# A change to a kernel

A Trainium2 kernel in raw Bass. Each change is traced through the code before it is run; then its result is given, and at the end why.

## The kernel

This version passes the check below. Parts that the changes do not touch are left out, as marked.

~~~python
from contextlib import ExitStack
import concourse.bass as bass
from concourse import mybir
F32 = mybir.dt.float32
F32R = mybir.dt.float32r
I32 = mybir.dt.int32
ALU = mybir.AluOpType
ACT = mybir.ActivationFunctionType
AXX = mybir.AxisListType.X
P = 128
EPS = 1e-5
LOG_EPS = 1e-8
NEG = -1e30
CUT = -3e38
SLOPE = 0.2
I, F, G, O = range(4)
def sync_names(nc, ctx, names):
    return {n: ctx.enter_context(nc.semaphore(n)) for n in names.split()}
def four_layers(nc, x_in, adj, adjT, Wg0, bg0, Wg1, bg1, WihT, WhhT, bihT, bhhT, WqkvT, Wo, W2, bias2,
                WlvT, a_col, WoutT, src_row, src_col, dst_row, dst_col, out):
    B = x_in.shape[0]
    T = C = P
    SKIPS = WihT.shape[1] // (4 * P)
    HEADS = a_col.shape[1]
    DH = C // HEADS
    E = src_row.shape[1]
    EC = E // P
    NB = 16
    TURNS = B // NB
    with ExitStack() as ctx:
        def sb(name, shape, dt=F32):
            return ctx.enter_context(nc.sbuf_tensor(name, shape, dt))
        passed = ctx.enter_context(nc.semaphore("passed"))
        def wait_apart(eng, sem, value):
            eng.wait_ge(sem, value)
            eng.sem_inc(passed, 1)
        def scope():
            stack = ctx.enter_context(ExitStack())
            return stack, lambda name, shape, dt=F32: stack.enter_context(nc.sbuf_tensor(name, shape, dt))
        x = sb("x", [P, B, C])
        ps = ctx.enter_context(nc.psum_tensor("ps", [P, 8, 512], F32))
        ident = sb("ident", [P, P])
# ... lines 43 to 54 left out
        w_lv = sb("w_lv", [P, 2, P])
        w_out = sb("w_out", [P, P])
        a_blk = sb("a_blk", [P, HEADS])
        iota_p = sb("iota_p", [P, EC])
        hot_s = sb("hot_s", [P, E])
        hot_d = sb("hot_d", [P, E])
        hot_sd = sb("hot_sd", [P, E])
        hot_sT = sb("hot_sT", [P, EC, P])
        hot_dT = sb("hot_dT", [P, EC, P])
        same = sb("same", [P, EC, E])
        cut_f = sb("cut_f", [P, E])
        cut_b = sb("cut_b", [P, E])
        log_a = sb("log_a", [P, EC])
        half = sb("half", [P, NB])
        stats = sb("stats", [P, NB, 6])
        mv = sb("mv", [P, NB, 2])
        rstd = sb("rstd", [P, NB])
        hn = sb("hn", [P, NB, C])
# ... lines 73 to 75 left out
        part, tmp = scope()
# ... lines 77 to 98 left out
        S = sync_names(nc, ctx, "ld_x0 ld_x ld_w made pool_link dve_link act_link pe_link")
        with nc.Block() as block:
            @block.sync
            def _(sp):
                sp.dma_start(x[:, 0:NB, :], x_in[0:NB].rearrange("b t c -> t b c")).then_inc(S["ld_x0"], 16)
                for dst, s in ((w_g[:, 0], Wg0), (w_g[:, 1], Wg1), (w_raw[:, 0], WihT),
                               (w_raw[:, 1], WhhT), (b_ih[:], bihT), (b_hh[:], bhhT),
# ... lines 106 to 120 left out
            def _(pool):
                n = [0]
                def link(ins):
                    n[0] += 1
                    ins.then_inc(S["pool_link"], 1)
                    pool.wait_ge(S["pool_link"], n[0])
# ... lines 127 to 146 left out
                link(nc.gpsimd.affine_select(out=a_blk[:], in_=a_blk[:], compare_op=ALU.is_ge, fill=0.0,
                                             base=DH - 1, pattern=[[DH, HEADS]], channel_multiplier=-1))
                nc.gpsimd.memset(log_a[:], 0.0).then_inc(S["made"], 1)
            @block.vector
            def _(dve):
                n = [0]
                def link(ins):
                    n[0] += 1
                    ins.then_inc(S["dve_link"], 1)
                    dve.wait_ge(S["dve_link"], n[0])
# ... lines 157 to 185 left out
                link(nc.vector.tensor_tensor(hot_sd[:], hot_s[:], hot_d[:], ALU.add))
# ... lines 187 to 199 left out
                link(nc.vector.tensor_reduce(rank[:], picked[:], AXX, ALU.add))
                nc.vector.tensor_scalar(rank[:], rank[:], LOG_EPS, None, ALU.add).then_inc(S["made"], 1)
            @block.scalar
            def _(act):
                act.wait_ge(S["made"], 4)
                nc.scalar.activation(log_a[:], rank[:], ACT.Ln).then_inc(S["act_link"], 1)
            @block.tensor
            def _(pe):
# ... lines 208 to 225 left out
        part.close()
        def norm_stats(b0, k, n, done, slot=0):
            for j in range(k, k + n):
                nc.vector.bn_stats(stats[:, slot + j],
                                   x[:, bass.ds(b0 + j, 1), :].rearrange("p a c -> p (a c)")).then_inc(done, 1)
        def norm_aggr(k, n, done):
            for j in range(k, k + n):
                nc.vector.bn_aggr(mv[:, j], stats[:, j]).then_inc(done, 1)
        def norm_apply(b0, k, n, done, slot=0):
            for j in range(k, k + n):
                nc.vector.tensor_scalar(hn[:, slot + j], x[:, bass.ds(b0 + j, 1), :].rearrange("p a c -> p (a c)"),
                                        mv[:, slot + j, 0:1], rstd[:, slot + j:slot + j + 1], ALU.subtract,
                                        ALU.mult).then_inc(done, 1)
        GB = NB // 2
        CH = GB * T // 512
        CB = 512 // T
        hT = tmp0("hT", [P, 2, GB, T])
        u = tmp0("u", [P, 2, GB, C])
        H = tmp0("H", [P, 2, GB, T])
# ... lines 245 to 257 left out
        NS = len(steps)
# ... lines 259 to 261 left out
        TG, TP = gates_before[NS], parts_before[NS]
        TRANSPOSE, U0, A0, U1, A1, STEP = range(6)
        OUT = STEP + NS
        ITEMS = OUT + 1
        BEHIND = 1
        def interleave(engine, item):
            def turn(i, first, last):
                for n in range(ITEMS):
                    item(i, 0, n, not last, not first)
                    if n >= BEHIND:
                        item(i, 1, n - BEHIND, not last, not first)
                    elif not first:
                        item(i - 1, 1, n - BEHIND + ITEMS, True, True)
# ... lines 275 to 280 left out
        def at(buf, p, j, b0, nb, w):
            return buf[:, b0:b0 + nb, j:j + p * (w - 1) + 1:p]
        inner = [not st[2] for st in steps[:-1]]
        def lo_sem(g, k):
            return sa(g, "a_lo" if inner[k] else "a_lo_end")
        def lo_count(i, k):
            kinds = [z == inner[k] for z in inner]
            return i * sum(kinds) + sum(kinds[:k + 1])
        def flat(buf, nb, w):
            return buf[:, 0:nb * w].rearrange("p (b w) -> p b w", b=nb)
# ... lines 291 to 296 left out
        A = [sync_names(nc, ctx, " ".join(f"{n}{g}" for n in
# ... lines 298 to 300 left out
        def sa(g, name):
            return A[g][f"{name}{g}"]
# ... lines 303 to 504 left out
        part, tmp = scope()
        W1 = 4
        QB = NB // W1
# ... lines 508 to 515 left out
        S = sync_names(nc, ctx, "b_stats b_aggr b_var b_rstd b_aff b_hn b_hTp b_hT b_qp b_q b_sp b_s b_max b_e b_pTp "
                                "b_pT b_yp b_y b_op b_inv b_o")
        def bank(g, k):
            return ps[:, 2 * g + k]
        def by4(ap, n=QB):
            return ap.rearrange("p (b t) -> p b t", b=n)
        with nc.Block() as block:
            @block.gpsimd
            def _(pool):
                with pool.Fori(0, TURNS) as i:
                    wait_apart(pool, S["b_aggr"], i * NB + NB)
                    nc.gpsimd.tensor_scalar(rstd[:], mv[:, :, 1], EPS, None, ALU.add).then_inc(S["b_var"], 1)
                    pool.wait_ge(S["b_var"], i + 1)
                    nc.gpsimd.tensor_tensor(rstd[:], rstd[:], half[:], ALU.pow).then_inc(S["b_rstd"], 1)
                    for g in range(W1):
                        wait_apart(pool, S["b_aff"], i * NB + (g + 1) * QB)
                        nc.gpsimd.tensor_scalar(hn[:, g * QB:(g + 1) * QB], hn[:, g * QB:(g + 1) * QB], 0.0, None,
                                                ALU.max).then_inc(S["b_hn"], 1)
            @block.vector
            def _(dve):
                def norm(i, g):
                    norm_stats(i * NB, g * QB, QB, S["b_stats"])
                    wait_apart(dve, S["b_stats"], i * NB + (g + 1) * QB)
                    norm_aggr(g * QB, QB, S["b_aggr"])
# ... lines 540 to 634 left out
        part, tmp = scope()
# ... lines 636 to 638 left out
        S = sync_names(nc, ctx, "c_stats c_aggr c_var c_rstd c_aff c_hn c_xb c_zp c_z0 c_z12 c_op c_o")
        with nc.Block() as block:
            @block.gpsimd
            def _(pool):
                def turn(i, first):
                    wait_apart(pool, S["c_aggr"], i * NB + NB)
                    nc.gpsimd.tensor_scalar(rstd[:], mv[:, :, 1], EPS, None, ALU.add).then_inc(S["c_var"], 1)
                    pool.wait_ge(S["c_var"], i + 1)
                    nc.gpsimd.tensor_tensor(rstd[:], rstd[:], half[:], ALU.pow).then_inc(S["c_rstd"], 1)
                    for g in range(W1):
                        wait_apart(pool, S["c_aff"], i * NB + (g + 1) * QB)
                        nc.gpsimd.tensor_scalar(hn[:, g * QB:(g + 1) * QB], hn[:, g * QB:(g + 1) * QB], 0.0, None,
                                                ALU.max).then_inc(S["c_hn"], 1)
                    for g in range(W1):
                        if not first:
                            pool.wait_ge(S["c_o"], i * W1 - W1 + g + 1)
                        nc.gpsimd.tensor_tensor(xb[:, g * QB:(g + 1) * QB], x[:, bass.ds(i * NB + g * QB, QB), :],
                                                bias2_bc[:].unsqueeze(1).to_broadcast([P, QB, C]),
                                                ALU.add).then_inc(S["c_xb"], 1)
                turn(0, True)
                with pool.Fori(1, TURNS) as i:
                    turn(i, False)
# ... lines 661 to 690 left out
            @block.scalar
            def _(act):
                with act.Fori(0, TURNS) as i:
                    for g in range(W1):
                        act.wait_ge(S["c_zp"], i * W1 + g + 1)
                        nc.scalar.activation(z12[:, g].rearrange("p b k t -> p (b k t)").rearrange(
                            "p (a n) -> p a n", a=2), ps[:, 4 * (g % 2) + 1:4 * (g % 2) + 3],
                                             ACT.Copy).then_inc(S["c_z12"], 1)
            @block.tensor
            def _(pe):
                def turn(i, first):
                    for h in range(2):
                        for g in (2 * h, 2 * h + 1):
# ... lines 704 to 731 left out
        part, tmp = scope()
        SB = P // HEADS
        SUPER = B // SB
        NG = SB // QB
        xq = tmp("xq", [P, 2, QB, C])
        xv = tmp("xv", [P, SB, C])
        rl = tmp("rl", [P, 2, 2, 512])
        lr = tmp("lr", [P, 2, QB, E])
        hT3 = tmp("hT3", [P, 2, QB, T])
        lg = tmp("lg", [P, EC, P])
        lgT = tmp("lgT", [P, E])
        fwd = tmp("fwd", [P, E])
        bwd = tmp("bwd", [P, E])
        expT = tmp("expT", [P, E])
        ex = tmp("ex", [P, EC, P])
        att = tmp("att", [P, EC, P])
        va = tmp("va", [P, 2, EC, QB, C])
        y3 = tmp("y3", [P, 2, QB, T])
        S = sync_names(nc, ctx, "d_stats d_aggr d_var d_rstd d_aff d_hn d_hTp d_hT d_xp d_xq d_xv d_zp d_rl d_lr d_lgp d_lg "
                                "d_lgTp d_lgT d_fb d_m d_sub d_exp d_exTp d_ex d_denp d_att d_vp d_va d_yp d_y "
                                "d_op d_o d_st")
        LGB = 7
        with nc.Block() as block:
            @block.gpsimd
            def _(pool):
                with pool.Fori(0, B // NB) as i:
                    wait_apart(pool, S["d_aggr"], i * NB + NB)
                    nc.gpsimd.tensor_scalar(rstd[:], mv[:, :, 1], EPS, None, ALU.add).then_inc(S["d_var"], 1)
                    pool.wait_ge(S["d_var"], i + 1)
                    nc.gpsimd.tensor_tensor(rstd[:], rstd[:], half[:], ALU.pow).then_inc(S["d_rstd"], 1)
            @block.sync
            def _(sp):
                with sp.Fori(0, B // QB) as i:
                    sp.wait_ge(S["d_o"], i + 1)
                    sp.dma_start(out[bass.ds(i * QB, QB)].rearrange("b t c -> t b c"),
                                 x[:, bass.ds(i * QB, QB), :]).then_inc(S["d_st"], 16)
                sp.wait_ge(S["d_st"], 16 * (B // QB))
            @block.vector
            def _(dve):
                with dve.Fori(0, SUPER) as s:
                    for n in range(0, NG, 2):
                        if n % 4 == 0:
                            i = s * (SB // NB) + n // 4
                            norm_stats(i * NB, 0, NB, S["d_stats"])
                            wait_apart(dve, S["d_stats"], i * NB + NB)
                            norm_aggr(0, NB, S["d_aggr"])
                            dve.wait_ge(S["d_rstd"], i + 1)
                            norm_apply(i * NB, 0, NB, S["d_hn"])
                        for g in range(2):
                            dve.wait_ge(S["d_xp"], s * NG + n + g + 1)
                            nc.vector.tensor_copy(xv[:, (n + g) * QB:(n + g + 1) * QB],
                                                  by4(ps[:, 3 * g + 2])).then_inc(S["d_xv"], 1)
                        for g in range(2):
                            for k in range(2):
                                dve.wait_ge(S["d_rl"], (s * NG + n + g) * 2 + k + 1)
                                nc.vector.scalar_tensor_tensor(
                                    lr[:, g, 2 * k:2 * k + 2].rearrange("p b e -> p (b e)"), ps[:, 3 * g + k], SLOPE,
                                    rl[:, g, k], ALU.mult, ALU.add).then_inc(S["d_lr"], 1)
                    dve.wait_ge(S["d_lgp"], s * NG + NG)
                    for c in range(EC):
                        nc.vector.tensor_scalar(lg[:, c], ps[:, LGB, c * P:(c + 1) * P], log_a[:, c:c + 1], None,
                                                ALU.add).then_inc(S["d_lg"], 1)
                    dve.wait_ge(S["d_lgTp"], s + 1)
                    nc.vector.tensor_copy(lgT[:], ps[:, 0, 0:E]).then_inc(S["d_lgT"], 1)
                    dve.wait_ge(S["d_lgT"], s + 1)
                    nc.vector.tensor_tensor_scan(fwd[:], cut_f[:], lgT[:], 0.0, ALU.add, ALU.max).then_inc(S["d_fb"], 1)
                    nc.vector.tensor_tensor_scan(bwd[:, ::-1], cut_b[:, ::-1], lgT[:, ::-1], 0.0, ALU.add,
                                                 ALU.max).then_inc(S["d_fb"], 1)
                    dve.wait_ge(S["d_fb"], 2 * s + 2)
                    nc.vector.tensor_tensor(fwd[:], fwd[:], bwd[:], ALU.max).then_inc(S["d_m"], 1)
                    dve.wait_ge(S["d_m"], s + 1)
                    nc.vector.tensor_tensor(bwd[:], lgT[:], fwd[:], ALU.subtract).then_inc(S["d_sub"], 1)
                    dve.wait_ge(S["d_exTp"], s + 1)
                    nc.vector.tensor_copy(ex[:].rearrange("p c n -> p (c n)"), ps[:, 1, 0:E]).then_inc(S["d_ex"], 1)
                    dve.wait_ge(S["d_denp"], s + 1)
                    nc.vector.reciprocal(att[:].rearrange("p c n -> p (c n)"), ps[:, 2, 0:E]).then_inc(S["d_ex"], 1)
                    dve.wait_ge(S["d_ex"], 2 * s + 2)
                    nc.vector.tensor_tensor(att[:], att[:], ex[:], ALU.mult).then_inc(S["d_att"], 1)
                    dve.wait_ge(S["d_att"], s + 1)
                    for n in range(NG):
                        g = n % 2
                        for c in range(EC):
                            dve.wait_ge(S["d_vp"], (s * NG + n) * EC + c + 1)
                            nc.vector.tensor_tensor(
                                va[:, g, c].rearrange("p b (h d) -> p (b h) d", h=HEADS),
                                ps[:, 3 * g + c].rearrange("p (n d) -> p n d", d=DH),
                                att[:, c, n * QB * HEADS:(n + 1) * QB * HEADS].unsqueeze(2).to_broadcast(
                                    [P, QB * HEADS, DH]), ALU.mult).then_inc(S["d_va"], 1)
                        if n > 0:
                            m = n - 1
                            dve.wait_ge(S["d_op"], s * NG + m + 1)
                            xs = x[:, bass.ds(s * SB + m * QB, QB), :]
                            nc.vector.tensor_tensor(xs, xs, by4(ps[:, 3 * (m % 2) + 2]), ALU.add).then_inc(S["d_o"], 1)
                    dve.wait_ge(S["d_op"], s * NG + NG)
                    xs = x[:, bass.ds(s * SB + (NG - 1) * QB, QB), :]
                    nc.vector.tensor_tensor(xs, xs, by4(ps[:, 3 * ((NG - 1) % 2) + 2]), ALU.add).then_inc(S["d_o"], 1)
            @block.scalar
            def _(act):
                with act.Fori(0, SUPER) as s:
                    for n in range(0, NG, 2):
                        for g in range(2):
                            act.wait_ge(S["d_hTp"], s * NG + n + g + 1)
                            nc.scalar.activation(hT3[:, g], by4(ps[:, 3 * g]), ACT.Relu).then_inc(S["d_hT"], 1)
                        for g in range(2):
                            act.wait_ge(S["d_xp"], s * NG + n + g + 1)
                            nc.scalar.activation(xq[:, g], by4(ps[:, 3 * g + 1]), ACT.Copy).then_inc(S["d_xq"], 1)
                        for g in range(2):
                            for k in range(2):
                                act.wait_ge(S["d_zp"], (s * NG + n + g) * 2 + k + 1)
                                nc.scalar.activation(rl[:, g, k], ps[:, 3 * g + k], ACT.Relu,
                                                     scale=1.0 - SLOPE).then_inc(S["d_rl"], 1)
                    act.wait_ge(S["d_sub"], s + 1)
                    nc.scalar.activation(expT[:], bwd[:], ACT.Exp).then_inc(S["d_exp"], 1)
                    for n in range(NG):
                        g = n % 2
                        act.wait_ge(S["d_yp"], s * NG + n + 1)
                        nc.scalar.activation(y3[:, g], by4(ps[:, 6]), ACT.Copy).then_inc(S["d_y"], 1)
            @block.tensor
            def _(pe):
                def turn(s, first):
                    for h in range(NG // 2):
                        ns = (2 * h, 2 * h + 1)
                        for n in ns:
                            g = n % 2
                            if h > 0:
                                pe.wait_ge(S["d_lr"], (s * NG + n - 1) * 2)
                            elif not first:
                                pe.wait_ge(S["d_o"], s * NG - 2 + g + 1)
                            pe.wait_ge(S["d_hn"], (s * NG + n + 1) * QB)
                            for b in range(QB):
                                ins = nc.tensor.transpose(ps[:, 3 * g, b * T:(b + 1) * T], hn[:, (n % 4) * QB + b],
                                                          ident[:])
                            ins.then_inc(S["d_hTp"], 1)
                        for n in ns:
                            g = n % 2
                            pe.wait_ge(S["d_hT"], s * NG + n + 1)
                            for k in range(2):
                                for b in range(QB):
                                    ins = nc.tensor.matmul(ps[:, 3 * g + 1 + k, b * C:(b + 1) * C], hT3[:, g, b],
                                                           w_lv[:, k], start=True, stop=True)
                            ins.then_inc(S["d_xp"], 1)
                        for n in ns:
                            g = n % 2
                            pe.wait_ge(S["d_xq"], s * NG + n + 1)
                            pe.wait_ge(S["d_xv"], s * NG + n + 1)
                            for k in range(2):
                                for b in range(2):
                                    ins = nc.tensor.matmul(ps[:, 3 * g + k, b * E:(b + 1) * E], xq[:, g, 2 * k + b],
                                                           hot_sd[:], start=True, stop=True)
                                ins.then_inc(S["d_zp"], 1)
                        for n in ns:
                            g = n % 2
                            pe.wait_ge(S["d_lr"], (s * NG + n + 1) * 2)
                            for b in range(QB):
                                for c in range(EC):
                                    col = c * P + (n * QB + b) * HEADS
                                    ins = nc.tensor.matmul(ps[:, LGB, col:col + HEADS],
                                                           lr[:, g, b, c * P:(c + 1) * P], a_blk[:],
                                                           start=True, stop=True)
                            ins.then_inc(S["d_lgp"], 1)
                    pe.wait_ge(S["d_lg"], s * EC + EC)
                    for c in range(EC):
                        ins = nc.tensor.transpose(ps[:, 0, c * P:(c + 1) * P], lg[:, c], ident[:])
                    ins.then_inc(S["d_lgTp"], 1)
                    pe.wait_ge(S["d_exp"], s + 1)
                    for c in range(EC):
                        ins = nc.tensor.transpose(ps[:, 1, c * P:(c + 1) * P], expT[:, c * P:(c + 1) * P], ident[:])
                    ins.then_inc(S["d_exTp"], 1)
                    pe.wait_ge(S["d_ex"], 2 * s + 1)
                    for c in range(EC):
                        for k in range(EC):
                            ins = nc.tensor.matmul(ps[:, 2, c * P:(c + 1) * P], same[:, k, c * P:(c + 1) * P], ex[:, k],
                                                   start=(k == 0), stop=(k == EC - 1))
                    ins.then_inc(S["d_denp"], 1)
                    pe.wait_ge(S["d_att"], s + 1)
                    for n in range(NG + 1):
                        if n < NG:
                            g = n % 2
                            if n >= 2:
                                pe.wait_ge(S["d_va"], (s * NG + n - 1) * EC)
                            for c in range(EC):
                                nc.tensor.matmul(ps[:, 3 * g + c], hot_d[:, c * P:(c + 1) * P],
                                                 xv[:, n * QB:(n + 1) * QB].rearrange("p b c -> p (b c)"),
                                                 start=True, stop=True).then_inc(S["d_vp"], 1)
                        if n > 0:
                            m = n - 1
                            g = m % 2
                            pe.wait_ge(S["d_va"], (s * NG + m + 1) * EC)
                            if m > 0:
                                pe.wait_ge(S["d_y"], s * NG + m)
                            for b in range(QB):
                                for c in range(EC):
                                    ins = nc.tensor.matmul(ps[:, 6, b * T:(b + 1) * T], va[:, g, c, b], hot_sT[:, c],
                                                           start=(c == 0), stop=(c == EC - 1))
                            ins.then_inc(S["d_yp"], 1)
                            pe.wait_ge(S["d_y"], s * NG + m + 1)
                            if m >= 2:
                                pe.wait_ge(S["d_o"], s * NG + m - 1)
                            for b in range(QB):
                                ins = nc.tensor.matmul(ps[:, 3 * g + 2, b * C:(b + 1) * C], y3[:, g, b], w_out[:],
                                                       start=True, stop=True)
                            ins.then_inc(S["d_op"], 1)
                turn(0, True)
                with pe.Fori(1, SUPER) as s:
                    turn(s, False)
def kernel(x, adj, L0_gnn_Wg0, L0_gnn_bg0, L0_gnn_Wg1, L0_gnn_bg1, L0_gnn_Wih, L0_gnn_Whh, L0_gnn_bih, L0_gnn_bhh,
# ... lines 938 to 942 left out
    def lay(a):
        return np.ascontiguousarray(a)
# ... lines 945 to 962 left out
    for name, a in laid.items():
        a = lay(a)
        arrays[f"in_{name}"] = a
        args[name] = nc.dram_tensor(f"in_{name}", a.shape, mybir.dt.from_np(a.dtype), kind="ExternalInput").ap()
    out = nc.dram_tensor("out", x.shape, F32, kind="ExternalOutput").ap()
# ... lines 968 to 970 left out
~~~

## The check

Each version is built for the chip and then run in the instruction-level simulator with its race detector on. The run must end, and the outputs must be finite and agree with the reference within bounds. A version can fail by a data race, a semaphore race, a deadlock, NaN or inf, wrong values, a read of memory that it has not written, or a refusal by the build. The simulator fills memory that was never written with NaN and refuses most reads of bytes that still belong to an earlier tile.

## Change 1, to the kernel above

~~~diff
--- before.py
+++ after.py
@@ -57,8 +57,8 @@
         a_blk = sb("a_blk", [P, HEADS])
         iota_p = sb("iota_p", [P, EC])
         hot_s = sb("hot_s", [P, E])
-        hot_d = sb("hot_d", [P, E])
-        hot_sd = sb("hot_sd", [P, E])
+        hot_d = sb("hot_d", [P, E], F32R)
+        hot_sd = sb("hot_sd", [P, E], F32R)
         hot_sT = sb("hot_sT", [P, EC, P])
         hot_dT = sb("hot_dT", [P, EC, P])
         same = sb("same", [P, EC, E])
@@ -183,7 +183,7 @@
                 link(nc.vector.tensor_copy(w_vo[:], ps[:, 3, P:2 * P]))
                 link(nc.vector.tensor_scalar(hot_s[:], srt[:, 0], iota_p[:, 0:1], None, ALU.is_equal))
                 link(nc.vector.tensor_scalar(hot_d[:], srt[:, 1], iota_p[:, 0:1], None, ALU.is_equal))
-                link(nc.vector.tensor_tensor(hot_sd[:], hot_s[:], hot_d[:], ALU.add))
+                link(nc.vector.tensor_tensor(hot_sd[:], hot_s[:], hot_d[:].bitcast(F32), ALU.add))
                 nc.vector.memset(is_less[:], 0.0).then_inc(S["made"], 1)
                 for c in range(EC):
                     link(nc.vector.tensor_scalar(hot_sT[:, c], iota_e[:, 0:P], srt_col[:, c, 0:1], None, ALU.is_equal))
@@ -730,210 +730,272 @@
                     turn(i, False)
         part.close()
         part, tmp = scope()
-        SB = P // HEADS
-        SUPER = B // SB
-        NG = SB // QB
-        xq = tmp("xq", [P, 2, QB, C])
-        xv = tmp("xv", [P, SB, C])
-        rl = tmp("rl", [P, 2, 2, 512])
-        lr = tmp("lr", [P, 2, QB, E])
-        hT3 = tmp("hT3", [P, 2, QB, T])
-        lg = tmp("lg", [P, EC, P])
-        lgT = tmp("lgT", [P, E])
-        fwd = tmp("fwd", [P, E])
-        bwd = tmp("bwd", [P, E])
-        expT = tmp("expT", [P, E])
-        ex = tmp("ex", [P, EC, P])
-        att = tmp("att", [P, EC, P])
-        va = tmp("va", [P, 2, EC, QB, C])
-        y3 = tmp("y3", [P, 2, QB, T])
-        S = sync_names(nc, ctx, "d_stats d_aggr d_var d_rstd d_aff d_hn d_hTp d_hT d_xp d_xq d_xv d_zp d_rl d_lr d_lgp d_lg "
-                                "d_lgTp d_lgT d_fb d_m d_sub d_exp d_exTp d_ex d_denp d_att d_vp d_va d_yp d_y "
-                                "d_op d_o d_st")
-        LGB = 7
+        NG = B // QB
+        GH = QB * HEADS
+        BH = B * HEADS // P
+        xv = tmp("xv", [P, B, C])
+        hT3 = tmp("hT3", [P, QB, T])
+        xq_hi = tmp("xq_hi", [P, QB, C], F32R)
+        xq_lo = tmp("xq_lo", [P, QB, C], F32R)
+        rl = tmp("rl", [P, 2, 512])
+        lr = tmp("lr", [P, QB, E])
+        lg = tmp("lg", [P, EC, B * HEADS])
+        S = sync_names(nc, ctx, "d_stats d_aggr d_var d_rstd d_hn d_hTp d_hT d_xp d_xqh d_xql d_xv d_zp d_rl d_lr "
+                                "d_lgp d_lg")
         with nc.Block() as block:
+            def steps_of(engine, step):
+                step(0, False, True, True, True)
+                step(1, True, True, True, True)
+                with engine.Fori(2, NG - 3) as n:
+                    step(n, True, True, True, True)
+                for n in range(NG - 3, NG):
+                    step(n, True, n + 1 < NG, n + 2 < NG, n + 3 < NG)
             @block.gpsimd
             def _(pool):
-                with pool.Fori(0, B // NB) as i:
-                    wait_apart(pool, S["d_aggr"], i * NB + NB)
-                    nc.gpsimd.tensor_scalar(rstd[:], mv[:, :, 1], EPS, None, ALU.add).then_inc(S["d_var"], 1)
-                    pool.wait_ge(S["d_var"], i + 1)
-                    nc.gpsimd.tensor_tensor(rstd[:], rstd[:], half[:], ALU.pow).then_inc(S["d_rstd"], 1)
+                with pool.Fori(0, NG) as n:
+                    wait_apart(pool, S["d_aggr"], n * QB + QB)
+                    nc.gpsimd.tensor_scalar(rstd[:, 0:QB], mv[:, 0:QB, 1], EPS, None, ALU.add).then_inc(S["d_var"], 1)
+                    pool.wait_ge(S["d_var"], n + 1)
+                    nc.gpsimd.tensor_tensor(rstd[:, 0:QB], rstd[:, 0:QB], half[:, 0:QB], ALU.pow).then_inc(
+                        S["d_rstd"], 1)
+            @block.vector
+            def _(dve):
+                def norm_sums(n):
+                    norm_stats(n * QB, 0, QB, S["d_stats"])
+                    wait_apart(dve, S["d_stats"], n * QB + QB)
+                    norm_aggr(0, QB, S["d_aggr"])
+                def step(n, _before, has1, has2, has3):
+                    dve.wait_ge(S["d_xqh"], n + 1)
+                    nc.vector.tensor_tensor(xq_lo[:], by4(ps[:, 1]), xq_hi[:].bitcast(F32), ALU.subtract).then_inc(
+                        S["d_xql"], 1)
+                    if has2:
+                        dve.wait_ge(S["d_hTp"], n + 2)
+                        dve.wait_ge(S["d_rstd"], n + 3)
+                        norm_apply((n + 2) * QB, 0, QB, S["d_hn"])
+                    if has3:
+                        norm_sums(n + 3)
+                    for k in range(2):
+                        dve.wait_ge(S["d_rl"], n * 2 + k + 1)
+                        nc.vector.scalar_tensor_tensor(
+                            lr[:, 2 * k:2 * k + 2].rearrange("p b e -> p (b e)"), ps[:, 3 + k], SLOPE, rl[:, k],
+                            ALU.mult, ALU.add).then_inc(S["d_lr"], 1)
+                    if _before:
+                        add_log(n - 1)
+                def add_log(n):
+                    dve.wait_ge(S["d_lgp"], n + 1)
+                    nc.vector.tensor_tensor(lg[:, :, bass.ds(n * GH, GH)],
+                                            ps[:, 5, 0:EC * GH].rearrange("p (c m) -> p c m", c=EC),
+                                            log_a[:].unsqueeze(2).to_broadcast([P, EC, GH]), ALU.add).then_inc(
+                                                S["d_lg"], 1)
+                norm_sums(0)
+                dve.wait_ge(S["d_rstd"], 1)
+                norm_apply(0, 0, QB, S["d_hn"])
+                norm_sums(1)
+                dve.wait_ge(S["d_hTp"], 1)
+                dve.wait_ge(S["d_rstd"], 2)
+                norm_apply(QB, 0, QB, S["d_hn"])
+                norm_sums(2)
+                steps_of(dve, step)
+                add_log(NG - 1)
+            @block.scalar
+            def _(act):
+                def relu_hT(n):
+                    act.wait_ge(S["d_hTp"], n + 1)
+                    nc.scalar.activation(hT3[:], by4(ps[:, 0]), ACT.Relu).then_inc(S["d_hT"], 1)
+                def step(n, _before, has1, has2, has3):
+                    act.wait_ge(S["d_xp"], n + 1)
+                    nc.scalar.activation(xq_hi[:], by4(ps[:, 1]), ACT.Copy).then_inc(S["d_xqh"], 1)
+                    nc.scalar.activation(xv[:, bass.ds(n * QB, QB), :], by4(ps[:, 2]), ACT.Copy).then_inc(
+                        S["d_xv"], 1)
+                    if has1:
+                        relu_hT(n + 1)
+                    for k in range(2):
+                        act.wait_ge(S["d_zp"], n * 2 + k + 1)
+                        if k == 0 and _before:
+                            act.wait_ge(S["d_lr"], n * 2)
+                        nc.scalar.activation(rl[:, k], ps[:, 3 + k], ACT.Relu, scale=1.0 - SLOPE).then_inc(
+                            S["d_rl"], 1)
+                relu_hT(0)
+                steps_of(act, step)
+            @block.tensor
+            def _(pe):
+                def transpose(n):
+                    pe.wait_ge(S["d_hn"], n * QB + QB)
+                    for b in range(QB):
+                        ins = nc.tensor.transpose(ps[:, 0, b * T:(b + 1) * T], hn[:, b], ident[:])
+                    ins.then_inc(S["d_hTp"], 1)
+                def logits(n, before=True):
+                    if before:
+                        pe.wait_ge(S["d_lg"], n)
+                    pe.wait_ge(S["d_lr"], n * 2 + 2)
+                    for b in range(QB):
+                        for c in range(EC):
+                            col = c * GH + b * HEADS
+                            ins = nc.tensor.matmul(ps[:, 5, col:col + HEADS], lr[:, b, c * P:(c + 1) * P], a_blk[:],
+                                                   start=True, stop=True)
+                    ins.then_inc(S["d_lgp"], 1)
+                def step(n, before, has1, has2, has3):
+                    pe.wait_ge(S["d_hT"], n + 1)
+                    if before:
+                        pe.wait_ge(S["d_xv"], n)
+                    for k in range(2):
+                        for b in range(QB):
+                            ins = nc.tensor.matmul(ps[:, 1 + k, b * C:(b + 1) * C], hT3[:, b], w_lv[:, k],
+                                                   start=True, stop=True)
+                    ins.then_inc(S["d_xp"], 1)
+                    if before:
+                        logits(n - 1, not (isinstance(n, int) and n == 1))
+                    if has1:
+                        transpose(n + 1)
+                    pe.wait_ge(S["d_xqh"], n + 1)
+                    pe.wait_ge(S["d_xql"], n + 1)
+                    for k in range(2):
+                        for b in range(2):
+                            dst = ps[:, 3 + k, b * E:(b + 1) * E]
+                            nc.tensor.matmul(dst, xq_hi[:, 2 * k + b], hot_sd[:], start=True, stop=False)
+                            ins = nc.tensor.matmul(dst, xq_lo[:, 2 * k + b], hot_sd[:], start=False, stop=True)
+                        ins.then_inc(S["d_zp"], 1)
+                transpose(0)
+                steps_of(pe, step)
+                logits(NG - 1)
+        fwd = tmp("fwd", [P, BH, E])
+        bwd = tmp("bwd", [P, BH, E])
+        expT = tmp("expT", [P, BH, E])
+        ex = tmp("ex", [P, EC, B * HEADS])
+        att = tmp("att", [P, EC, B * HEADS])
+        xv_hi = tmp("xv_hi", [P, QB * C], F32R)
+        xv_lo = tmp("xv_lo", [P, QB * C], F32R)
+        va = tmp("va", [P, EC, QB, C])
+        y3 = tmp("y3", [P, QB, T])
+        S = sync_names(nc, ctx, "e_lgTp e_fb e_m e_sub e_exp e_exTp e_ex e_denp e_inv e_att e_xvh e_xvl e_vp e_va "
+                                "e_yp e_y e_op e_o e_st")
+        with nc.Block() as block:
             @block.sync
             def _(sp):
-                with sp.Fori(0, B // QB) as i:
-                    sp.wait_ge(S["d_o"], i + 1)
-                    sp.dma_start(out[bass.ds(i * QB, QB)].rearrange("b t c -> t b c"),
-                                 x[:, bass.ds(i * QB, QB), :]).then_inc(S["d_st"], 16)
-                sp.wait_ge(S["d_st"], 16 * (B // QB))
+                with sp.Fori(0, NG) as n:
+                    sp.wait_ge(S["e_o"], n + 1)
+                    sp.dma_start(out[bass.ds(n * QB, QB)].rearrange("b t c -> t b c"),
+                                 x[:, bass.ds(n * QB, QB), :]).then_inc(S["e_st"], 16)
+                sp.wait_ge(S["e_st"], 16 * NG)
+            @block.gpsimd
+            def _(pool):
+                def low_values(n):
+                    pool.wait_ge(S["e_xvh"], n + 1)
+                    nc.gpsimd.tensor_tensor(xv_lo[:], xv[:, bass.ds(n * QB, QB), :].rearrange("p b c -> p (b c)"),
+                                            xv_hi[:].bitcast(F32), ALU.subtract).then_inc(S["e_xvl"], 1)
+                with pool.Fori(0, NG) as n:
+                    low_values(n)
             @block.vector
             def _(dve):
-                with dve.Fori(0, SUPER) as s:
-                    for n in range(0, NG, 2):
-                        if n % 4 == 0:
-                            i = s * (SB // NB) + n // 4
-                            norm_stats(i * NB, 0, NB, S["d_stats"])
-                            wait_apart(dve, S["d_stats"], i * NB + NB)
-                            norm_aggr(0, NB, S["d_aggr"])
-                            dve.wait_ge(S["d_rstd"], i + 1)
-                            norm_apply(i * NB, 0, NB, S["d_hn"])
-                        for g in range(2):
-                            dve.wait_ge(S["d_xp"], s * NG + n + g + 1)
-                            nc.vector.tensor_copy(xv[:, (n + g) * QB:(n + g + 1) * QB],
-                                                  by4(ps[:, 3 * g + 2])).then_inc(S["d_xv"], 1)
-                        for g in range(2):
-                            for k in range(2):
-                                dve.wait_ge(S["d_rl"], (s * NG + n + g) * 2 + k + 1)
-                                nc.vector.scalar_tensor_tensor(
-                                    lr[:, g, 2 * k:2 * k + 2].rearrange("p b e -> p (b e)"), ps[:, 3 * g + k], SLOPE,
-                                    rl[:, g, k], ALU.mult, ALU.add).then_inc(S["d_lr"], 1)
-                    dve.wait_ge(S["d_lgp"], s * NG + NG)
+                for s in range(BH):
+                    src = ps[:, s // 2, (s % 2) * E:(s % 2 + 1) * E]
+                    dve.wait_ge(S["e_lgTp"], s + 1)
+                    nc.vector.tensor_tensor_scan(fwd[:, s], cut_f[:], src, 0.0, ALU.add, ALU.max).then_inc(
+                        S["e_fb"], 1)
+                    nc.vector.tensor_tensor_scan(bwd[:, s, ::-1], cut_b[:, ::-1], src[:, ::-1], 0.0, ALU.add,
+                                                 ALU.max).then_inc(S["e_fb"], 1)
+                    dve.wait_ge(S["e_fb"], 2 * s + 2)
+                    nc.vector.tensor_tensor(fwd[:, s], fwd[:, s], bwd[:, s], ALU.max).then_inc(S["e_m"], 1)
+                    dve.wait_ge(S["e_m"], s + 1)
+                    nc.vector.tensor_tensor(bwd[:, s], src, fwd[:, s], ALU.subtract).then_inc(S["e_sub"], 1)
+                for c in range(EC):
+                    dve.wait_ge(S["e_exTp"], BH)
+                    nc.vector.tensor_copy(ex[:, c], ps[:, 2 + c]).then_inc(S["e_ex"], 1)
+                for c in range(EC):
+                    dve.wait_ge(S["e_denp"], c + 1)
+                    nc.vector.reciprocal(att[:, c], ps[:, 4 + c]).then_inc(S["e_inv"], 1)
+                for c in range(EC):
+                    dve.wait_ge(S["e_inv"], c + 1)
+                    nc.vector.tensor_tensor(att[:, c], att[:, c], ex[:, c], ALU.mult).then_inc(S["e_att"], 1)
+                dve.wait_ge(S["e_att"], EC)
+                def weigh(n):
                     for c in range(EC):
-                        nc.vector.tensor_scalar(lg[:, c], ps[:, LGB, c * P:(c + 1) * P], log_a[:, c:c + 1], None,
-                                                ALU.add).then_inc(S["d_lg"], 1)
-                    dve.wait_ge(S["d_lgTp"], s + 1)
-                    nc.vector.tensor_copy(lgT[:], ps[:, 0, 0:E]).then_inc(S["d_lgT"], 1)
-                    dve.wait_ge(S["d_lgT"], s + 1)
-                    nc.vector.tensor_tensor_scan(fwd[:], cut_f[:], lgT[:], 0.0, ALU.add, ALU.max).then_inc(S["d_fb"], 1)
-                    nc.vector.tensor_tensor_scan(bwd[:, ::-1], cut_b[:, ::-1], lgT[:, ::-1], 0.0, ALU.add,
-                                                 ALU.max).then_inc(S["d_fb"], 1)
-                    dve.wait_ge(S["d_fb"], 2 * s + 2)
-                    nc.vector.tensor_tensor(fwd[:], fwd[:], bwd[:], ALU.max).then_inc(S["d_m"], 1)
-                    dve.wait_ge(S["d_m"], s + 1)
-                    nc.vector.tensor_tensor(bwd[:], lgT[:], fwd[:], ALU.subtract).then_inc(S["d_sub"], 1)
-                    dve.wait_ge(S["d_exTp"], s + 1)
-                    nc.vector.tensor_copy(ex[:].rearrange("p c n -> p (c n)"), ps[:, 1, 0:E]).then_inc(S["d_ex"], 1)
-                    dve.wait_ge(S["d_denp"], s + 1)
-                    nc.vector.reciprocal(att[:].rearrange("p c n -> p (c n)"), ps[:, 2, 0:E]).then_inc(S["d_ex"], 1)
-                    dve.wait_ge(S["d_ex"], 2 * s + 2)
-                    nc.vector.tensor_tensor(att[:], att[:], ex[:], ALU.mult).then_inc(S["d_att"], 1)
-                    dve.wait_ge(S["d_att"], s + 1)
-                    for n in range(NG):
-                        g = n % 2
-                        for c in range(EC):
-                            dve.wait_ge(S["d_vp"], (s * NG + n) * EC + c + 1)
-                            nc.vector.tensor_tensor(
-                                va[:, g, c].rearrange("p b (h d) -> p (b h) d", h=HEADS),
-                                ps[:, 3 * g + c].rearrange("p (n d) -> p n d", d=DH),
-                                att[:, c, n * QB * HEADS:(n + 1) * QB * HEADS].unsqueeze(2).to_broadcast(
-                                    [P, QB * HEADS, DH]), ALU.mult).then_inc(S["d_va"], 1)
-                        if n > 0:
-                            m = n - 1
-                            dve.wait_ge(S["d_op"], s * NG + m + 1)
-                            xs = x[:, bass.ds(s * SB + m * QB, QB), :]
-                            nc.vector.tensor_tensor(xs, xs, by4(ps[:, 3 * (m % 2) + 2]), ALU.add).then_inc(S["d_o"], 1)
-                    dve.wait_ge(S["d_op"], s * NG + NG)
-                    xs = x[:, bass.ds(s * SB + (NG - 1) * QB, QB), :]
-                    nc.vector.tensor_tensor(xs, xs, by4(ps[:, 3 * ((NG - 1) % 2) + 2]), ALU.add).then_inc(S["d_o"], 1)
+                        dve.wait_ge(S["e_vp"], n * EC + c + 1)
+                        nc.vector.tensor_tensor(
+                            va[:, c].rearrange("p b (h d) -> p (b h) d", h=HEADS),
+                            ps[:, c].rearrange("p (n d) -> p n d", d=DH),
+                            att[:, c, bass.ds(n * GH, GH)].unsqueeze(2).to_broadcast([P, GH, DH]),
+                            ALU.mult).then_inc(S["e_va"], 1)
+                def finish(n):
+                    xs = x[:, bass.ds(n * QB, QB), :]
+                    dve.wait_ge(S["e_op"], n + 1)
+                    nc.vector.tensor_tensor(xs, xs, by4(ps[:, 7]), ALU.add).then_inc(S["e_o"], 1)
+                weigh(0)
+                with dve.Fori(0, NG - 1) as n:
+                    weigh(n + 1)
+                    finish(n)
+                finish(NG - 1)
             @block.scalar
             def _(act):
-                with act.Fori(0, SUPER) as s:
-                    for n in range(0, NG, 2):
-                        for g in range(2):
-                            act.wait_ge(S["d_hTp"], s * NG + n + g + 1)
-                            nc.scalar.activation(hT3[:, g], by4(ps[:, 3 * g]), ACT.Relu).then_inc(S["d_hT"], 1)
-                        for g in range(2):
-                            act.wait_ge(S["d_xp"], s * NG + n + g + 1)
-                            nc.scalar.activation(xq[:, g], by4(ps[:, 3 * g + 1]), ACT.Copy).then_inc(S["d_xq"], 1)
-                        for g in range(2):
-                            for k in range(2):
-                                act.wait_ge(S["d_zp"], (s * NG + n + g) * 2 + k + 1)
-                                nc.scalar.activation(rl[:, g, k], ps[:, 3 * g + k], ACT.Relu,
-                                                     scale=1.0 - SLOPE).then_inc(S["d_rl"], 1)
-                    act.wait_ge(S["d_sub"], s + 1)
-                    nc.scalar.activation(expT[:], bwd[:], ACT.Exp).then_inc(S["d_exp"], 1)
-                    for n in range(NG):
-                        g = n % 2
-                        act.wait_ge(S["d_yp"], s * NG + n + 1)
-                        nc.scalar.activation(y3[:, g], by4(ps[:, 6]), ACT.Copy).then_inc(S["d_y"], 1)
+                def high_values(n, before):
+                    if before:
+                        act.wait_ge(S["e_vp"], n * EC)
+                        act.wait_ge(S["e_xvl"], n)
+                    nc.scalar.activation(xv_hi[:], xv[:, bass.ds(n * QB, QB), :].rearrange("p b c -> p (b c)"),
+                                         ACT.Copy).then_inc(S["e_xvh"], 1)
+                def copy_y(n):
+                    act.wait_ge(S["e_yp"], n + 1)
+                    nc.scalar.activation(y3[:], by4(ps[:, 6]), ACT.Copy).then_inc(S["e_y"], 1)
+                high_values(0, False)
+                for s in range(BH):
+                    act.wait_ge(S["e_sub"], s + 1)
+                    nc.scalar.activation(expT[:, s], bwd[:, s], ACT.Exp).then_inc(S["e_exp"], 1)
+                high_values(1, True)
+                with act.Fori(0, NG - 2) as n:
+                    copy_y(n)
+                    high_values(n + 2, True)
+                copy_y(NG - 2)
+                copy_y(NG - 1)
             @block.tensor
             def _(pe):
-                def turn(s, first):
-                    for h in range(NG // 2):
-                        ns = (2 * h, 2 * h + 1)
-                        for n in ns:
-                            g = n % 2
-                            if h > 0:
-                                pe.wait_ge(S["d_lr"], (s * NG + n - 1) * 2)
-                            elif not first:
-                                pe.wait_ge(S["d_o"], s * NG - 2 + g + 1)
-                            pe.wait_ge(S["d_hn"], (s * NG + n + 1) * QB)
-                            for b in range(QB):
-                                ins = nc.tensor.transpose(ps[:, 3 * g, b * T:(b + 1) * T], hn[:, (n % 4) * QB + b],
-                                                          ident[:])
-                            ins.then_inc(S["d_hTp"], 1)
-                        for n in ns:
-                            g = n % 2
-                            pe.wait_ge(S["d_hT"], s * NG + n + 1)
-                            for k in range(2):
-                                for b in range(QB):
-                                    ins = nc.tensor.matmul(ps[:, 3 * g + 1 + k, b * C:(b + 1) * C], hT3[:, g, b],
-                                                           w_lv[:, k], start=True, stop=True)
-                            ins.then_inc(S["d_xp"], 1)
-                        for n in ns:
-                            g = n % 2
-                            pe.wait_ge(S["d_xq"], s * NG + n + 1)
-                            pe.wait_ge(S["d_xv"], s * NG + n + 1)
-                            for k in range(2):
-                                for b in range(2):
-                                    ins = nc.tensor.matmul(ps[:, 3 * g + k, b * E:(b + 1) * E], xq[:, g, 2 * k + b],
-                                                           hot_sd[:], start=True, stop=True)
-                                ins.then_inc(S["d_zp"], 1)
-                        for n in ns:
-                            g = n % 2
-                            pe.wait_ge(S["d_lr"], (s * NG + n + 1) * 2)
-                            for b in range(QB):
-                                for c in range(EC):
-                                    col = c * P + (n * QB + b) * HEADS
-                                    ins = nc.tensor.matmul(ps[:, LGB, col:col + HEADS],
-                                                           lr[:, g, b, c * P:(c + 1) * P], a_blk[:],
-                                                           start=True, stop=True)
-                            ins.then_inc(S["d_lgp"], 1)
-                    pe.wait_ge(S["d_lg"], s * EC + EC)
+                for s in range(BH):
                     for c in range(EC):
-                        ins = nc.tensor.transpose(ps[:, 0, c * P:(c + 1) * P], lg[:, c], ident[:])
-                    ins.then_inc(S["d_lgTp"], 1)
-                    pe.wait_ge(S["d_exp"], s + 1)
+                        ins = nc.tensor.transpose(ps[:, s // 2, (s % 2) * E + c * P:(s % 2) * E + (c + 1) * P],
+                                                  lg[:, c, s * P:(s + 1) * P], ident[:])
+                    ins.then_inc(S["e_lgTp"], 1)
+                for s in range(BH):
+                    pe.wait_ge(S["e_exp"], s + 1)
                     for c in range(EC):
-                        ins = nc.tensor.transpose(ps[:, 1, c * P:(c + 1) * P], expT[:, c * P:(c + 1) * P], ident[:])
-                    ins.then_inc(S["d_exTp"], 1)
-                    pe.wait_ge(S["d_ex"], 2 * s + 1)
+                        ins = nc.tensor.transpose(ps[:, 2 + c, s * P:(s + 1) * P], expT[:, s, c * P:(c + 1) * P],
+                                                  ident[:])
+                    ins.then_inc(S["e_exTp"], 1)
+                pe.wait_ge(S["e_ex"], EC)
+                for c in range(EC):
+                    for k in range(EC):
+                        ins = nc.tensor.matmul(ps[:, 4 + c], same[:, k, c * P:(c + 1) * P], ex[:, k],
+                                               start=(k == 0), stop=(k == EC - 1))
+                    ins.then_inc(S["e_denp"], 1)
+                def values(n):
+                    pe.wait_ge(S["e_xvh"], n + 1)
+                    pe.wait_ge(S["e_xvl"], n + 1)
                     for c in range(EC):
-                        for k in range(EC):
-                            ins = nc.tensor.matmul(ps[:, 2, c * P:(c + 1) * P], same[:, k, c * P:(c + 1) * P], ex[:, k],
-                                                   start=(k == 0), stop=(k == EC - 1))
-                    ins.then_inc(S["d_denp"], 1)
-                    pe.wait_ge(S["d_att"], s + 1)
-                    for n in range(NG + 1):
-                        if n < NG:
-                            g = n % 2
-                            if n >= 2:
-                                pe.wait_ge(S["d_va"], (s * NG + n - 1) * EC)
-                            for c in range(EC):
-                                nc.tensor.matmul(ps[:, 3 * g + c], hot_d[:, c * P:(c + 1) * P],
-                                                 xv[:, n * QB:(n + 1) * QB].rearrange("p b c -> p (b c)"),
-                                                 start=True, stop=True).then_inc(S["d_vp"], 1)
-                        if n > 0:
-                            m = n - 1
-                            g = m % 2
-                            pe.wait_ge(S["d_va"], (s * NG + m + 1) * EC)
-                            if m > 0:
-                                pe.wait_ge(S["d_y"], s * NG + m)
-                            for b in range(QB):
-                                for c in range(EC):
-                                    ins = nc.tensor.matmul(ps[:, 6, b * T:(b + 1) * T], va[:, g, c, b], hot_sT[:, c],
-                                                           start=(c == 0), stop=(c == EC - 1))
-                            ins.then_inc(S["d_yp"], 1)
-                            pe.wait_ge(S["d_y"], s * NG + m + 1)
-                            if m >= 2:
-                                pe.wait_ge(S["d_o"], s * NG + m - 1)
-                            for b in range(QB):
-                                ins = nc.tensor.matmul(ps[:, 3 * g + 2, b * C:(b + 1) * C], y3[:, g, b], w_out[:],
-                                                       start=True, stop=True)
-                            ins.then_inc(S["d_op"], 1)
-                turn(0, True)
-                with pe.Fori(1, SUPER) as s:
-                    turn(s, False)
+                        nc.tensor.matmul(ps[:, c], hot_d[:, c * P:(c + 1) * P], xv_hi[:], start=True, stop=False)
+                        nc.tensor.matmul(ps[:, c], hot_d[:, c * P:(c + 1) * P], xv_lo[:], start=False,
+                                         stop=True).then_inc(S["e_vp"], 1)
+                def aggregate(n):
+                    pe.wait_ge(S["e_va"], n * EC + EC)
+                    for b in range(QB):
+                        for c in range(EC):
+                            ins = nc.tensor.matmul(ps[:, 6, b * T:(b + 1) * T], va[:, c, b], hot_sT[:, c],
+                                                   start=(c == 0), stop=(c == EC - 1))
+                    ins.then_inc(S["e_yp"], 1)
+                def project(n, before):
+                    pe.wait_ge(S["e_y"], n + 1)
+                    if before:
+                        pe.wait_ge(S["e_o"], n)
+                    for b in range(QB):
+                        ins = nc.tensor.matmul(ps[:, 7, b * C:(b + 1) * C], y3[:, b], w_out[:], start=True, stop=True)
+                    ins.then_inc(S["e_op"], 1)
+                values(0)
+                aggregate(0)
+                values(1)
+                project(0, False)
+                with pe.Fori(1, NG - 1) as n:
+                    aggregate(n)
+                    values(n + 1)
+                    project(n, True)
+                aggregate(NG - 1)
+                project(NG - 1, True)
 def kernel(x, adj, L0_gnn_Wg0, L0_gnn_bg0, L0_gnn_Wg1, L0_gnn_bg1, L0_gnn_Wih, L0_gnn_Whh, L0_gnn_bih, L0_gnn_bhh,
            L1_gnn_Wqkv, L1_gnn_Wo, L2_gnn_W, L2_gnn_bias, L3_gnn_W_lin, L3_gnn_W_val, L3_gnn_a, L3_gnn_W_out,
            L3_gnn_src, L3_gnn_dst):
~~~

### Trace

1. The diff, in order.
   - `hot_d`, `hot_sd`: dtype becomes F32R, same bytes. The add that makes `hot_sd` reads `hot_d` through a bitcast.
   - The last phase is split into two blocks. Block d has NG = B // QB steps. It uses `xv`, `hT3`, `xq_hi`, `xq_lo`, `rl`, `lr`, `lg`, banks 0 to 5 and the d_ semaphores.
   - Block e adds `fwd`, `bwd`, `expT`, `ex`, `att`, `xv_hi`, `xv_lo`, `va`, `y3`, with banks 0 to 7 and the e_ semaphores. It has BH softmax parts, then NG value steps.
   - The `SUPER` loop and its double buffers are removed.

2. Shapes. QB = 16 // 4 = 4. Bank 3+k holds two E-wide pieces, so E = 256 and EC = 2. `ex[:, c]` is copied from a whole bank `ps[:, 2 + c]`, so B*HEADS must be 512, giving BH = 4. The split between B and HEADS is not printed.

3. Space. With B = 128, `xv` takes 64 KiB. The rest of both blocks is 2+4+4+4+4+12+8+4+4+2 = 48 KiB, and `x` is another 64 KiB, for 176 KiB. The persistent weights are partly left out, so the total cannot be formed. With B = 64 it is far smaller.

4. F32R operands. The z matmuls pair `xq_hi`/`xq_lo` with `hot_sd`, and the value matmuls pair `hot_d` with `xv_hi`/`xv_lo`: F32R on both sides. Each is written by an ACT, DVE or Pool instruction under that dtype, and the Pool one touches only SBUF. Any other use of `hot_d` would lie in left-out lines. One-hot values 0, 1 and 2 need few mantissa bits, and the high/low split keeps most of the value. Nothing printed is illegal here.

5. Block d, normalisation. The DVE preamble makes sums 0, apply 0, sums 1, apply 1 (after `d_hTp` 1), sums 2. Step n waits `d_hTp` n+2 and `d_rstd` n+3, applies n+2, then makes sums n+3. Is `mv` overwritten while Pool reads it? `d_rstd` n+3 means Pool has finished block n+2. Does Pool overwrite `rstd` under an apply? Pool waits for the later `d_aggr`, which the DVE raises after that apply. Both are ordered.

6. Block d, PE and ACT. Can bank 0 be overwritten before the relu? `transpose(n+1)` follows `pe.wait_ge(S["d_hT"], n + 1)`. Bank 1: `d_xqh` and `d_xql` n are waited for before the next step's xp. Bank 2: `d_xv` n. Banks 3 and 4: `logits(n-1)` waits `d_lr` 2n before z of step n. Bank 5: `logits(n-1)` waits `d_lg` n-1, skipped only for logits 0. `rl` is guarded by `act.wait_ge(S["d_lr"], n * 2)`. `lr` for n is written after `d_rl`, hence after z of n and so after `logits(n-1)`; PE matmuls complete in program order.

7. Progress in block d. Step 0: PE does xp 0, transpose 1 (needs `d_hn` 8, in the preamble), then z 0. DVE apply 2 waits `d_hTp` 2, which transpose 1 gives. Middle n = 5: transpose 6 needs 28 applies, made by DVE step 4; `logits(4)` needs `d_lg` 4, made by `add_log(3)` in DVE step 4. Last n = NG-1: no transpose, and `logits(NG-1)` needs `d_lg` NG-1, from `add_log(NG-2)`. There is no cycle. The flags at NG-3, NG-2 and NG-1 stop apply and sums at NG-1.

8. Accumulation bits. In z, each `dst` half runs start=True then start=False consecutively. The second half's start clears the bank's bits, but the first group is already complete. The value matmuls fill a bank each, high then low. These sums are sound.

9. Block e, first loop. PE runs, with no wait between trips:
   `nc.tensor.transpose(ps[:, s // 2, (s % 2) * E + c * P:...], lg[:, c, s * P:(s + 1) * P], ident[:])`, then `e_lgTp` +1.
   - s = 0: bank 0, columns 0..255.
   - s = 1: bank 0, columns 256..511.
   - s = 2 and 3: bank 1, the two halves.

   DVE waits `e_lgTp` s+1 and then reads `src = ps[:, s // 2, ...]` in both scans and in the final subtract.

10. Question: what orders the DVE scan of s = 0 against the PE transpose of s = 1? DVE is released at `e_lgTp` = 1, while PE goes straight on to write bank 0, columns 256..511. DVE does not wait for 2, and PE waits on nothing until `e_exp` 1, after all four trips. So a DVE read and a PE write of bank 0, on all four quadrants, are unordered. The bytes are disjoint, but the Trainium skill's PSUM page says a TensorE write and a VectorE read in one bank and quadrant at once raise a collision even at disjoint columns, and that guarding goes by bank and quadrant. The pair s = 2, 3 in bank 1 has the same form, though PE is probably finished there before DVE arrives.

11. Does timing spare s = 0? PE has its two s = 1 transposes queued directly behind the increment, and DVE starts a 256-column scan on it. The windows are adjacent and nothing keeps them apart. In block d, by contrast, every bank handoff is complete before another engine enters.

12. The rest of the softmax. Banks 2 and 3 are read only after `e_exTp` reaches BH = 4. Banks 4 and 5 are one per c, each read after its own `e_denp`. The `bwd`/`fwd` steps wait on `e_fb` and `e_m`. DVE reads `ex` after `e_denp`, which follows the PE wait for `e_ex` 2. These are ordered.

13. Value loop. `values(0)` reuses banks 0 and 1 after the `e_ex` wait, which follows every DVE subtract. `values(n+1)` follows `aggregate(n)`'s wait for `e_va` 2n+2. `weigh(n+1)` overwrites `va` only after `e_vp` from matmuls behind aggregate n. `xv_hi` waits `e_vp` and `e_xvl`, `y3` is ordered through `e_yp`, and bank 7 through `e_o` n. First trip: `high_values(1)` needs `e_vp` 2, from `values(0)`. Last: `copy_y(NG-1)` needs aggregate NG-1. No cycle appears, and the output DMA waits `e_o` n+1.

14. Weighing. One fault stands: the two-per-bank packing of the logit transposes, where DVE reads one half of bank 0 while PE writes the other with no order between them. No deadlock, stale read or wrong sum was found, and space cannot be settled. The forecast is a PSUM bank conflict at s = 0 and 1 of the second block. The remaining doubt is whether the detector judges by bank or only by overlapping bytes.

Verdict before the run: it fails with a data race (chance of passing: 40 in 100).

### Result

The version failed with a data race.

~~~text
PsumBankConflict: PSUM bank conflict (core 0): DVE READ(ps) and the earlier PE WRITE(ps) both use PSUM bank 0, partitions 0-31, and nothing orders them: the earlier instruction is PE instruction #6017 and engine DVE is only synchronized with PE instructions through #6015.
Prior Instruction I-6353 :  PE Matmult out=[dt.float32@ps_set+384:[[4096, 128], [1, 128]]] in=[dt.float32@ident_set:[[128, 128], [1, 128]], dt.float32@lg_set+640:[[1024, 128], [1, 128]]] start_tensor_calc=True stop_tensor_calc=True is_transpose=True tile_size=(128, 128) tile_position=(0, 0)  update:S[e_lgTp]++1
Current Instruction I-6217 : DVE TensorScalarPtr wait:S[e_lgTp]>=1 out=[dt.float32@fwd_set:[[1024, 128], [1, 256]]] in=[dt.float32@cut_f_set:[[256, 128], [1, 256]], 0, dt.float32@ps_set:[[4096, 128], [1, 256]]] op0=AluOpType.add reverse0=False op1=AluOpType.max reverse1=False apply_transpose=False is_tensor_scalar_addr=False is_scalar_tensor_tensor=True is_tensor_tensor_scan=True negate_second_output=False  update:S[e_fb]++1
~~~

## Trying a fix

Step 10 found this fault. I-6353, PE #6017, writes `ps_set+384`, the second transpose of s = 1. I-6217, the forward scan of s = 0, waits only for `e_lgTp` 1, which covers PE through #6015. The DVE must wait for both trips of each bank.

~~~diff
--- before.py
+++ after.py
@@ -890,5 +890,5 @@
                 for s in range(BH):
                     src = ps[:, s // 2, (s % 2) * E:(s % 2 + 1) * E]
-                    dve.wait_ge(S["e_lgTp"], s + 1)
+                    dve.wait_ge(S["e_lgTp"], (s // 2) * 2 + 2)
                     nc.vector.tensor_tensor_scan(fwd[:, s], cut_f[:], src, 0.0, ALU.add, ALU.max).then_inc(
                         S["e_fb"], 1)
~~~

Trips 0 and 1 now wait for 2, trips 2 and 3 for 4, so no PE write of a bank is left when the DVE reads it. With BH = 4 the PE raises all four without waiting, so no deadlock arises. Banks 2 to 7 are handed over whole. What remains is a fault hidden behind the first one, such as F32R rounding in the values or the left-out lines; passing is likely. Chance of passing: 85 in 100.

The patched version passed the check.

The run confirms that the wait on `(s // 2) * 2 + 2` ends the conflict and deadlocks nothing; the patched version was not run on a chip. It cures the fault and keeps the change, giving up the overlap of one trip's scan with the next trip's transposes in its bank. "The DVE must wait" is too strong: a PE wait on `e_sub` before the bank's second trip would order them too.

## Why change 1 failed

Two engines are kept apart in PSUM by bank and quadrant, not by address: the Trainium skill's PSUM page states it, and the detector judges the same way.

The passing kernel also used bank 0 for `lgT`, but with one s per turn, and PE waited on `d_exp` before going on.

A chip is exposed too: by the page an overlap raises `PSUM_COLLISION`, status 1004, and the read mostly returns wrong data. Whether the windows overlap on a chip was not run.

The trace in hindsight. The forecast was right, and steps 9 and 10 decided it. Step 2's E = 256, EC = 2 and BH = 4 agree with the strides in the message (256 for `cut_f`, 1024 for `lg` and `fwd`). Steps 3 and 4 rested partly on left-out lines. Step 11's overlap in time and step 10's "probably finished" for bank 1 are guesses about timing. The result settles the doubt in step 14: the detector judges by bank and partitions, not by overlapping bytes. The failing run stopped at this fault, but the patched version passes with the same block d, tiles and F32R operands, which settles space and build for them and shows no second fault under this check.

To carry over. When a change packs the results of several trips into one PSUM bank, check that no other engine reads or writes the bank while PE is still free to write the next one there; disjoint columns do not separate them, a wait or another bank (or quadrant) does.
